# Transformer block: adaptive layer norm, causal attention and GELU MLP

A Trainium2 kernel in raw Bass, and a series of changes to it. Each change is traced through the code, then its result is given.

The kernel normalises 512-row blocks of `x`, modulates them with coefficients formed from `cond`, and multiplies them by `Wqkv` in float32 split into a high and a low part. The first three blocks run alone. After that, bodies of 40 steps compute scores, exponentials, sums and values for two groups of four heads while later blocks' Q, K and V items are formed in `psA` and stored to DRAM through the rings `qk_hl` and `vout`. TensorE forms products, the Scalar engine copies and exponentiates, the Vector engine and GpSimd split, mask, add and normalise, and the SP and Scalar queues carry the DMAs. Projection and MLP follow in 256-row blocks. All engines are separate queues in one block, ordered against one another by counted semaphores.

## The inputs

The reference program's inputs, by name, type and shape:

~~~text
x: float32 [8, 1024, 512]
cond_1024: float32 [8, 512]
L0_cond_Wqkv: float32 [512, 1536]
L0_cond_Wproj: float32 [512, 512]
L0_cond_bproj: float32 [512]
L0_cond_W1: float32 [512, 2048]
L0_cond_b1: float32 [2048]
L0_cond_W2: float32 [2048, 512]
L0_cond_b2: float32 [512]
L0_cond_g1: float32 [512]
L0_cond_be1: float32 [512]
L0_cond_g2: float32 [512]
L0_cond_be2: float32 [512]
L0_cond_Wada: float32 [512, 3072]
L0_cond_bada: float32 [3072]
~~~

## The kernel

This version passes the check below. Parts that the changes do not touch are left out, as marked.

~~~python
from contextlib import ExitStack
import concourse.bass as bass
from concourse import mybir
ALU = mybir.AluOpType
ACT = mybir.ActivationFunctionType
AX_X = mybir.AxisListType.X
F32 = mybir.dt.float32
F32R = mybir.dt.float32r
BF16 = mybir.dt.bfloat16
P = 128
EPS = 1e-5
MASKED = -1e30
LOWEST = -3e38
GH = 4
HALF = 512
QUART = 256
NCH = 20
SLOTS = NCH // 2
BODY_STEPS = 2 * NCH
BODY_SLOTS = 2 * SLOTS
ERING = 8
SRING = 2
XB = 512
NXR = XB // P
AHEAD = 3
A_TURNS = 4
A_NQK, A_NV = 8, 4
A_ITEMS = A_NQK + A_NV
A_MM = 12
A_SHARES = ((6, 0, 6), (2, 8, 2), (6, 0, 6), (1, 5, 1, 5), (2, 8, 2), (5, 1, 5, 1)) * 2
A_STORE_LAG = 2
LATE_END, HIGH_LATE, LOW_LATE, STORE_LATE = 5, 2, 3, 4
Q, K = 0, 1
HIGH = (1, 0)
LOW = (0, 1)
QK_RING = 4
V_RING = 4
TURN_AT, TURN_AFTER = (23, 29, 33, 35), (7, 9, 10, 11)
TURN_AFTER_ALONE = (7, 8, 9, 10)
SPLIT_AT, SPLIT_LAST_AT = {37: 0, 38: 1, 39: 2}, 0
LOAD_X_AT = (2, 3, 4, 5)
LN_STATS_AT, LN_AGGR_AT, LN_NORM_AT = (8, 10, 12, 14), 15, (17, 18, 19, 20)
MAX_AT = {1: (1, 3), 3: (1, 4), 5: (1, 5), 7: (1, 6), 9: (1, 7), 11: (1, 8)} | {15: (2, 0), 17: (2, 1), 19: (2, 2)}
MAX_ALONE_AT = {(1, 5): (0, 0), (1, 6): (0, 1), (1, 7): (0, 2), (1, 8): (0, 3), (1, 9): (0, 4), (2, 0): (0, 5),
                (2, 1): (0, 6), (2, 3): (0, 7), (2, 4): (0, 8), (2, 7): (1, 0), (2, 8): (1, 1), (2, 9): (1, 2)}
TURN_ALONE_AT, PLACE_ALONE_AT = (2, 6), (2, 8)
MOD_FORM_AT, MOD_TURN_AT = 7, 9
JOIN_AT, MAX_TURN_AT = 12, 14
PLACE_AT = {15: (1, 1), 1: (0, 0)}
LOAD_MAX_AT, LOAD_V_AT = 9, 12
O_COPY_AT = {10: (0, 0), 16: (0, 1), 0: (1, 2), 2: (1, 3)}
O_STORE_AT = {11: (0, 0), 17: (0, 1), 1: (1, 2), 3: (1, 3)}
LOAD_QK_AT = {8: 3, 14: 2, 18: 1}
LOAD_K0_AT, LOAD_Q0_AT = 2, 0
RA = 256
OUT_LAG = 3
ATT_AT, ATT_SPLIT_AT, BASE_AT = 0, 1, 4
INVERT_AT, INVERT_FIRST_AT = {5: (0,), 7: (1,), 14: (2,), 15: (3,)}, {6: (0,), 7: (1,), 14: (2,), 15: (3,)}
PROJECT_AT = (4, 5)
RESIDUAL_AT = (5, 6)
STATS_AT, RSTD_AT, NORM_AT, TURN2_AT, MODULATE2_AT, REST_AT = 7, 8, 9, {9: (0,), 10: (1,), 11: (2,), 12: (3,)}, 12, 15
ROWS_HI_AT, ROWS_LO_AT = 13, 14
TURN2_SECOND_AT, SOONER = {9: (0, 1), 10: (2,), 11: (3,)}, 1
FINISH_AT = OUT_LAG - 1
FIRST_LOAD_AT, FIRST_GATES_AT, FIRST_RELOAD_AT = 12, 20, 30
FIRST_PROJECT_AT, FIRST_RSTD_AT, FIRST_MODULATE_AT = (25, 26), 28, 37
FIRST_HIDDEN = 2
LAST_OUT = ((13, 0), (14, 0), (13, 1), (15, 0), (14, 1), (15, 1))
W2_SHIFT, W2_EARLY, W2_EARLY_AT = 4, 2, 36
PIECE_BODY = 13
PIECE_AT = {7: 0, 15: 1, 23: 2, 31: 3}
PIECE_LOW_LAG = 2
SMALL = sum(-(-n // 8) * 8 for n in (128, 64, 64, 32, 24, 8, 4, 4, 32, 64, 32, 128))
# ... lines 74 to 80 left out
MAXES = (
# ... lines 82 to 91 left out
NMX = len(MAXES)
MASKED_PIECES = [n for n, (_, diag) in enumerate(MAXES) if diag is not None]
def placed(chunks):
    return [(*chunk, sum(c[3] for c in chunks[:n])) for n, chunk in enumerate(chunks)]
CHUNKS = score_chunks()
DIAG = [c for c, (_, kt, q0, _) in enumerate(CHUNKS) if q0 == P * kt]
DIAG_SLOTS = [i for i in range(SLOTS) if 2 * i in DIAG]
OTHER_SLOTS = [i for i in range(SLOTS) if i not in DIAG_SLOTS]
SUM_GROUPS = {True: [(0, 1, 2), (3,), (4, 5)] + [(i,) for i in range(6, SLOTS)], False: [(i,) for i in range(SLOTS)]}
HALF_ADDED = [i for g in SUM_GROUPS[True] for i in g[1:]]
HALF_ADDS = len(HALF_ADDED)
def sum_place(h, i, with_a):
    groups = SUM_GROUPS[with_a]
    n = next(n for n, g in enumerate(groups) if i in g)
    last = groups[n - SRING][-1]
    return (h * len(groups) + n) % SRING, groups[n], last if n >= SRING else last - SLOTS
SUMS_END = {with_a: [g[-1] for g in groups] for with_a, groups in SUM_GROUPS.items()}
assert all({groups[-2][-1], groups[-1][-1]} <= set(DIAG_SLOTS) and groups[-1] == (9,) for groups in SUM_GROUPS.values())
LAST_SLOT = {CHUNKS[2 * i][0]: i for i in DIAG_SLOTS}
# ... lines 111 to 119 left out
def item_ended(s):
    at = item_at(s) if s >= 0 else None
    return at[0] if at and at[2] == A_MM and at[1] < A_MM else None
def mod_place(n, half):
    return (32 * (2 * n + half), 0, 0) if n < 2 else (32 * (n - 2), 1, 256 * half)
def wait(eng, sem, value):
    if isinstance(value, int) and value <= 0:
        return
    eng.wait_ge(sem, value)
def build(nc, x, cond, Wqkv, Wproj, bproj, W1, b1, W2, b2, g1, be1, g2, be2, Wada, bada, out):
    B, T, D = x.shape
    H, HD = 16, 32
    F = W1.shape[1]
    KT = D // P
    FT = F // P
    ROWS = B * T
    QK3 = 3 * D
    SCALE = float(HD) ** -0.5
    IPB = H // GH
    NIT = B * IPB
    NU = NIT // 2
    NXB = ROWS // XB
    NA = ROWS // RA
    NR = RA // P
    KTN = T // P
# ... lines 145 to 147 left out
    qk_dram = nc.dram_tensor("qk_split", (2, IPB, P, 2, ROWS), F32, kind="Internal").ap()
    v_dram = nc.dram_tensor("values", (ROWS, D), F32, kind="Internal").ap()
    o_dram = nc.dram_tensor("attended", (D, ROWS), F32, kind="Internal").ap()
    s_dram = nc.dram_tensor("sums", (H, ROWS), F32, kind="Internal").ap()
    mod_dram = nc.dram_tensor("modulation", (6, B, D), F32, kind="Internal").ap()
    with ExitStack() as keep:
        sems = {}
        def sem(name):
            if name not in sems:
                sems[name] = keep.enter_context(nc.semaphore(name))
            return sems[name]
        def sb(stack, name, shape, dt=F32):
            return stack.enter_context(nc.sbuf_tensor(name, shape, dt))
        def sb_full_low(stack, name, shape):
            with nc.sbuf_tensor(name + "_full", shape, F32) as full:
                pass
            return full, sb(stack, name + "_l", shape, F32R)
        def psum(stack, name, shape):
            return stack.enter_context(nc.psum_tensor(name, shape, F32))
# ... lines 167 to 179 left out
        with nc.sbuf_tensor("wada", [P, 6, KT, D], F32) as wada:
# ... lines 181 to 256 left out
        A_NLO = A_NQK
# ... lines 258 to 263 left out
        def w2_at(m):
            return (m + W2_SHIFT) % FT
        def w2_piece(t, n):
            return t[:, w2_at(2 * n):w2_at(2 * n) + 2, :]
        def mod_turned(n, k):
            at = mod_place(n, k // 2)[0]
            return psS[:, at // 32, k * B:(k + 1) * B]
        def past(eng, name):
            eng.sem_inc(sem(f"past_{name}"), 1)
        def group(u, ahead):
            i = u * 2 + ahead
            return i // IPB, i % IPB
        def score_bank(s, hp, with_a):
            n = (2 * s + hp) % (2 if with_a else 3)
            return (psT[:, n, :] if n < 2 else psA[:, 1, :]).rearrange("p (h q) -> p h q", h=2)
        def normalised(ia):
            return xn_first if isinstance(ia, int) and ia <= AHEAD else xin[:]
        def modulated(ia, k):
            return normalised(ia).rearrange("p r (k c) -> p k r c", k=KT)[:, k]
        def ended(u, s, with_a, after_a):
            if s >= 0:
                return (u + AHEAD, item_ended(s)) if with_a and item_ended(s) is not None else None
            return (u - 1 + AHEAD, item_ended(s + BODY_STEPS)) if after_a and item_ended(s + BODY_STEPS) is not None \
                else None
        def formed(u, s, lag, late, with_a, after_a):
            if (s - late) % NCH == LATE_END:
                return ended(u, s - late, with_a, after_a)
            return ended(u, s - lag, with_a, after_a) if (s - lag) % NCH != LATE_END else None
        def item_bank(n, alone):
            return n % 2 if alone and n <= TURN_AFTER_ALONE[0] else 1
        def turn_bank(ia, k, alone):
            return 1 if not alone else 0 if ia > 0 else k % 2
        def key_cols(kt, par):
            c = P * kt + (T if kt < 2 and par else 0)
            return slice(c, c + P)
        block = keep.enter_context(nc.Block())
        @block.sync
        def _(sp):
# ... lines 302 to 321 left out
            def store_gates():
                for n in (2, 5):
                    at, part, _ = mod_place(n, 0)
                    sp.wait_ge(sem("mod_ready"), n + 3)
                    past(sp, "sp")
                    sp.dma_start(mod_dram[n], mod[at:at + B, part]).then_inc(sem("mod_stored"), 16)
            def a_store(ia, n):
                sp.wait_ge(sem("a_lo_done"), ia * A_NLO + n + 1)
                past(sp, "sp")
                sp.dma_start(qk_dram[n % 2, n // 2, :, :, bass.ds(ia * XB, XB)],
                             qk_hl[:, n % QK_RING]).then_inc(qk_stored[n % QK_RING], 16)
            def o_store(u, it, n):
                i = u * 2 + it
                b, hg = i // IPB, i % IPB
                sp.wait_ge(sem("o_copied"), i * 4 + n + 1)
                past(sp, "sp")
                cols = bass.ds(b * T + QUART * (3 - n), QUART)
                sp.dma_start(o_dram[bass.ds(hg * P, P), cols], o_sb[:, n % 2, 0:QUART]).then_inc(o_stored[n % 2], 16)
                sp.dma_start(s_dram[bass.ds(hg * GH, GH), cols], o_sb[0:P:HD, n % 2, QUART:2 * QUART])\
                  .then_inc(o_stored[n % 2], 16)
            def load_rows(u, ahead, p, kind, tile, cols, done):
                b, hg = group(u, ahead)
                src = qk_dram[kind, hg].rearrange("(j c) s r -> j c s r", j=GH) if isinstance(u, int) else \
# ... lines 345 to 348 left out
                sp.dma_start(tile[2 * HD:3 * HD, :, cols].bitcast(F32),
                             src[:, :, HIGH[kind]].rearrange("j c r -> c j r")).then_inc(done[p], 16)
            def load_k(u, ahead, p):
                wait(sp, sem("scores_ready"),
# ... lines 353 to 377 left out
            def load_v(u, ahead):
                b, hg = group(u, ahead)
                for s in range(V_RING):
                    sp.wait_ge(v_stored[s], (b + 1) * (2 * A_NV // V_RING * 16))
                    past(sp, "sp")
                wait(sp, sem("pv_done"), u * BODY_SLOTS + (ahead - 1) * SLOTS)
                past(sp, "sp")
                src = v_dram[bass.ds(b * T, T)].rearrange("(k p) c -> p k c", p=P)
# ... lines 386 to 408 left out
            sp.wait_ge(sem("mod_stored"), 32)
            sp.wait_ge(sem("mod_turned"), 2)
            load_v(0, 0)
            for n in range(2, A_NQK):
# ... lines 413 to 435 left out
            def load_gate2(u, par):
                wait(sp, sem("y_added"), 2 * (u - 1) if not isinstance(u, int) or u > 0 else 0)
                load_gate(gate2[par][:], 5, u, sem("gate2_loaded"))
            def store_rows(u, par):
                sp.wait_ge(sem("y_added"), 2 * u + 2)
                sp.dma_start(out_rows[bass.ds(u * RA, RA)].rearrange("(r p) d -> p r d", p=P), x1[par][:])\
                  .then_inc(sem(f"out_stored{par}"), 16)
# ... lines 443 to 462 left out
            def w2_load(n):
                sp.dma_start(w2_piece(w2_full, n), w2_v[:, 2 * n:2 * n + 2, :]).then_inc(sem(f"w2_loaded{n}"), 16)
            def load_piece(u, q):
                n = (u - PIECE_BODY) * 4 + q
                sp.wait_ge(sem("a_formed"), NXB * A_ITEMS)
                if isinstance(u, int) and u == NU - 1:
                    src = wp_v[:, 2 * q:2 * q + 2]
# ... lines 470 to 473 left out
                sp.dma_start(dst, src).then_inc(sem(f"w1p_loaded{q}"), 16)
            def body(u, with_a, with_ln, after_a, pieces):
                last = isinstance(u, int) and u == NU - 1
                for s in range(BODY_STEPS):
# ... lines 478 to 518 left out
            o_store(NU - 1, 1, 2)
            sp.wait_ge(sem("pv_done"), NIT * SLOTS)
            for n in range(W2_EARLY, W2_PIECES // 2):
                w2_load(n)
# ... lines 523 to 544 left out
        def _(pe):
# ... lines 546 to 550 left out
            pe.wait_ge(sem("silu_ready"), 1)
            def modulation(first, end):
                for n in range(first, end):
                    pe.wait_ge(sem(f"wada_loaded{n}"), 16)
                jobs = [(n, half) for n in range(first, end) for half in range(2)] if first == 0 else \
                    [(n, None) for n in range(first, end)]
                for k in range(KT):
                    for n, half in jobs:
                        at, part, c = mod_place(n, half or 0)
                        cols = slice(0, D) if half is None else slice(256 * half, 256 * (half + 1))
                        w = cols.stop - cols.start
                        mm = pe.matmul(psT[at:at + B, part, c:c + w], sT[:, k, :], wada[:, n, k, cols],
                                       start=(k == 0), stop=(k == KT - 1), skip_group_check=True)
                mm.then_inc(sem("mod_formed"), 1)
            def mod_turn(shift, scale, ready):
                pe.wait_ge(sem("mod_ready"), ready)
                for n in (shift, scale):
                    for k in range(KT):
                        at, part, first = mod_place(n, k // 2)
                        mm = pe.transpose(mod_turned(n, k), mod[at:at + B, part, first + k % 2 * P:first + (k % 2 + 1) * P],
                                          ident[at:at + B, at:at + B])
                mm.then_inc(sem("mod_turned"), 1)
            modulation(0, 2)
            mod_turn(0, 1, 4)
            def a_turn(ia, k, alone):
                bank = turn_bank(ia, k, alone)
                if k == 0:
                    pe.wait_ge(sem("xn_ready"), ia + 1)
                if not alone:
                    pe.wait_ge(sem("a_copied"), (ia - 1) * A_ITEMS + TURN_AFTER[k])
                elif ia > 0 and k == 0:
                    pe.wait_ge(sem("a_copied"), (ia - 1) * A_ITEMS + TURN_AFTER_ALONE[0])
                elif ia > 0:
                    pe.wait_ge(sem("a_modulated"), ia * A_TURNS + k)
                elif k >= 2:
                    pe.wait_ge(sem("a_modulated"), k - 1)
                for r in range(NXR):
                    mm = pe.transpose(psA[:, bank, r * P:(r + 1) * P], normalised(ia)[:, r, k * P:(k + 1) * P], ident[:])
                mm.then_inc(sem("a_turned"), 1)
            def a_item(ia, n, first, end, alone, turns):
                bank = item_bank(n, alone)
                if first == 0:
# ... lines 593 to 596 left out
                    elif alone and n == 1:
                        pe.wait_ge(sem("a_copied"), ia * A_ITEMS)
                    elif alone and n <= TURN_AFTER_ALONE[0]:
                        pe.wait_ge(sem("a_copied"), ia * A_ITEMS + n - 1)
                    elif turns and n in TURN_AFTER:
                        pe.wait_ge(sem("a_modulated"), (ia + 1) * A_TURNS + TURN_AFTER.index(n) + 1)
                    else:
                        pe.wait_ge(sem("a_copied"), ia * A_ITEMS + n)
                for q in range(first, end):
                    k = q // 3
# ... lines 607 to 621 left out
            def max_item(u, ahead, n, masks):
                i = u * 2 + ahead
                if n == 0:
                    pe.wait_ge(max_loaded[ahead % 2], (u + ahead // 2 + 1) * 32)
                    wait(pe, sem("m_turned"), i)
                wait(pe, sem("max_reduced"), i * NMX + n)
                for qt, part, k0, w, col in placed(MAXES[n][0]):
                    for h in range(GH):
                        rows = slice(HD * h, HD * (h + 1))
                        mm = pe.matmul(psS[:, h, col:col + w], qmx[rows, ahead % 2, qt * P:(qt + 1) * P],
                                       kmx[rows, ahead % 2, k0:k0 + w], start=True, stop=True,
                                       skip_group_check=True)
                chunks, diag = MAXES[n]
                if masks and diag is not None:
                    for h in range(GH):
                        at = psS[:, h].rearrange("p (j c) -> p j c", c=P)[:, diag]
                        mm = pe.matmul(at, ident_b[:], mask_b[:].to_broadcast([P, len(chunks) if diag.step else 1, P]),
                                       start=False, stop=True, skip_group_check=True)
                mm.then_inc(sem("max_formed"), 1)
# ... lines 641 to 644 left out
            def scores(u, s, hp, with_a):
# ... lines 646 to 653 left out
                first = 2 * s + hp
                wait(pe, sem("exp_done"), u * (2 * BODY_STEPS) + (first - 1 if with_a or first < 3 else first - 2))
                bank = score_bank(s, hp, with_a)
                for d in range(2):
# ... lines 658 to 661 left out
            def added_sums(u, t, with_a):
                h, i = divmod(t, SLOTS)
                place, slots, _ = sum_place(h, i, with_a)
                pe.wait_ge(sem("added"), (u * 2 + h) * SLOTS + i + 1)
                past(pe, "pe")
                for hd in range(GH):
# ... lines 668 to 671 left out
            def values(u, t):
# ... lines 673 to 682 left out
                else:
                    pe.wait_ge(sem("exp_done"), (u * BODY_STEPS + 2 * t + 2) * 2)
                past(pe, "pe")
                for d in range(2):
# ... lines 687 to 694 left out
            def diagonal_sums(u, t):
# ... lines 696 to 700 left out
                if i in DIAG_SLOTS:
                    place, slots, _ = sum_place(h, i, with_a)
                    first = 0 if len(slots) > 1 else P
                    if first:
                        for hd in range(GH):
                            pe.matmul(psO[HD * hd:HD * (hd + 1), QUART:QUART + P], ones[:],
                                      e[:, 2 * t % ERING, hd, 0:P], start=False, stop=True, skip_group_check=True)
                    pe.wait_ge(sem("added"), it * SLOTS + i + 1)
                    past(pe, "pe")
                    for hd in range(GH):
# ... lines 711 to 767 left out
                    if last and s in FIRST_PROJECT_AT:
                        project(0, 0, FIRST_PROJECT_AT.index(s))
            for k in range(A_TURNS):
                a_turn(0, k, True)
            for ia in range(AHEAD):
                for n in range(A_ITEMS):
                    if ia == 0 and n < 2:
                        pe.wait_ge(sem("wqkv_lo"), n + 1)
                    if ia == 0 and n == A_NQK:
                        pe.wait_ge(sem("wqkv_lo_pool"), KT)
                    a_item(ia, n, 0, A_MM, True, False)
                    if (ia, n) == (0, MOD_FORM_AT):
                        modulation(2, 6)
# ... lines 781 to 800 left out
            def hidden(u, par, m):
                if m == 0:
                    pe.wait_ge(sem("rows_lo"), u + 1)
                if isinstance(u, int) and u == 0 and m == 0:
                    pe.wait_ge(sem("exp_done"), NU * BODY_STEPS * 2)
                if isinstance(u, int) and u == 0 and m == 2:
                    pe.wait_ge(sem("o_copied"), 4 * NIT)
# ... lines 808 to 858 left out
        def _(act):
# ... lines 860 to 867 left out
            for n, v in enumerate((g1, be1, g2, be2)):
                act.dma_start(gb[:, n], v).then_inc(sem("small_loaded"), 16)
            act.wait_ge(sem("cond_turned"), 1)
            act.activation(silu[:, 0], psA[:, 0, 0:KT * B], ACT.Exp, scale=-1.0).then_inc(sem("cond_exp"), 1)
            act.dma_start(b1c[:], b1).then_inc(sem("small_loaded"), 16)
            for n in range(2, 6):
                load_bada(n, None)
            def a_modulate(ia, k, alone):
                b = ia // 2
                act.wait_ge(sem("a_turned"), ia * A_TURNS + k + 1)
                ca, cb = (coef[:, w, b, k:k + 1] if isinstance(ia, int) else
                          coef[:, w, bass.ds(b, 1), k] for w in (0, 1))
                act.activation(modulated(ia, k), psA[:, turn_bank(ia, k, alone), :].rearrange("p (r c) -> p r c", c=P),
                               ACT.Identity, scale=ca, bias=cb).then_inc(sem("a_modulated"), 1)
            def a_copy(ia, n, alone):
                if n < A_NQK:
                    wait(act, qk_stored[n % QK_RING], (ia * (A_NQK // QK_RING) + n // QK_RING) * 16)
                    dst, src = qk_hl[:, n % QK_RING, LOW[n % 2]], psA[:, item_bank(n, alone), :]
                else:
                    m = n - A_NQK
                    wait(act, v_stored[m % V_RING], (ia * (A_NV // V_RING) + m // V_RING) * 16)
                    dst, src = vout[:, m % V_RING], psA[:, item_bank(n, alone), :]
                act.wait_ge(sem("a_formed"), ia * A_ITEMS + n + 1)
                act.activation(dst, src, ACT.Copy).then_inc(sem("a_copied"), 1)
            def exps(u, s, with_a):
                c = s % NCH
                w = CHUNKS[c][3]
                if s % 2 == 0:
                    wait(act, sem("pv_done"), u * BODY_SLOTS + s // 2 - 2)
                    wait(act, sem("added"), u * BODY_SLOTS + s // 2 - 3)
                for hp in range(2):
                    act.wait_ge(sem("scores_ready"), (u * BODY_STEPS + s) * 2 + hp + 1)
                    act.activation(e[:, s % ERING, 2 * hp:2 * hp + 2, 0:w], score_bank(s, hp, with_a)[:, :, 0:w],
                                   ACT.Exp, scale=SCALE).then_inc(sem("exp_done"), 1)
            def o_copy(u, it, n):
                i = u * 2 + it
                wait(act, o_stored[n % 2], i * 64 + n // 2 * 32)
                act.wait_ge(sem("pv_done"), i * SLOTS + LAST_SLOT[3 - n] + 1)
                act.activation(o_sb[:, n % 2, :], psO, ACT.Copy).then_inc(sem("o_copied"), 1)
            def piece_high(u, q):
                n = (u - PIECE_BODY) * 4 + q
# ... lines 909 to 911 left out
            def v_store(ia, n):
                m = n - A_NQK
                act.wait_ge(sem("a_copied"), ia * A_ITEMS + n + 1)
                past(act, "act")
                act.dma_start(v_dram[bass.ds(ia * XB + m * P, P)], vout[:, m]).then_inc(v_stored[m], 16)
            def place_max(u, ahead, half):
                wait(act, sem("scores_ready"),
                     u * (2 * BODY_STEPS) + (ahead - 1) * (2 * NCH) + 4 * (LAST_SLOT[2 * half] + 1))
                act.wait_ge(sem("m_turned"), u * 2 + ahead + 1)
                past(act, "act")
                act.dma_start(qst[96:97, half].rearrange("a j q -> a (j q)").bitcast(F32),
                              m_row[16 * half:16 * half + 16, :].bitcast(F32)).then_inc(m_loaded[half], 16)
            def modulate2(u, par):
                b = u // IPB
                act.wait_ge(sem("turned2"), 4 * u + 4)
                for k in range(KT):
                    ca, cb = (coef[:, w, b, k:k + 1] if isinstance(u, int) else
                              coef[:, w, bass.ds(b, 1), k] for w in (2, 3))
                    a = act.activation(a_full[par][:, k, :], a_full[par][:, k, :], ACT.Identity, scale=ca, bias=cb)
                a.then_inc(sem("y2_done"), 1)
            def w2_high(n):
                if n == 0:
                    act.wait_ge(sem("pv_done"), NIT * SLOTS - 2)
                    act.wait_ge(sem("added"), NIT * SLOTS - 2)
                if n == W2_EARLY:
                    act.wait_ge(sem("added"), NIT * SLOTS)
                act.wait_ge(sem(f"w2_loaded{n}"), 16)
                act.activation(w2_piece(w2_h, n), w2_piece(w2_full, n), ACT.Copy).then_inc(sem("w2_hi"), 1)
            def body(u, with_a, with_ln, after_a, pieces):
                last = isinstance(u, int) and u == NU - 1
                for s in range(BODY_STEPS):
# ... lines 943 to 945 left out
                        if not (isinstance(u, int) and u == 0 and h < back):
                            o_copy(u, h - back, n)
                    exps(u, s, with_a)
                    item = ended(u, s - 1, with_a, after_a)
                    if item and item[1] >= A_NQK:
                        v_store(*item)
                    if r in PLACE_AT and not (last and h + PLACE_AT[r][0] == 2):
                        place_max(u, h + PLACE_AT[r][0], PLACE_AT[r][1])
                    if with_a and item_ended(s) is not None:
                        a_copy(u + AHEAD, item_ended(s), False)
                    if with_ln and s in TURN_AT:
                        a_modulate(u + AHEAD + 1, TURN_AT.index(s), False)
                    if s in PIECE_AT and PIECE_AT[s] < pieces:
                        piece_high(u, PIECE_AT[s])
                    if last and s == FIRST_MODULATE_AT:
                        act.wait_ge(sem("small_loaded"), 5 * 16)
                        modulate2(0, 0)
            def wqkv_high(c):
                act.wait_ge(sem(f"wqkv_loaded{c}"), 16)
                cols = slice(c * D, (c + 1) * D)
                act.activation(wqkv_h[:, :, cols], wqkv[:, :, cols], ACT.Copy).then_inc(sem("wqkv_hi"), 1)
            def a_high_alone(ia, n):
                act.wait_ge(sem("a_copied"), ia * A_ITEMS + n + 1)
                act.activation(qk_hl[:, n % QK_RING, HIGH[n % 2]].bitcast(F32R), qk_hl[:, n % QK_RING, LOW[n % 2]],
                               ACT.Copy).then_inc(sem("qk_hi"), 1)
            wqkv_high(0)
            act.wait_ge(sem("coef_ready"), KT)
            for k in range(A_TURNS):
                a_modulate(0, k, True)
            for c in (1, 2):
                wqkv_high(c)
            for ia in range(AHEAD):
                for n in range(A_ITEMS):
                    a_copy(ia, n, True)
                    if n < A_NQK:
                        a_high_alone(ia, n)
                    if n > A_NQK:
                        v_store(ia, n - 1)
                    if n in TURN_AFTER_ALONE:
                        a_modulate(ia + 1, TURN_AFTER_ALONE.index(n), True)
                    if (ia, n) == PLACE_ALONE_AT:
                        place_max(0, 0, 1)
                v_store(ia, A_ITEMS - 1)
            act.wait_ge(sem("masks_ready"), 1)
            act.activation(mask_b[:], mask_q[:, 0], ACT.Copy).then_inc(sem("products_ready"), 1)
            act.wait_ge(sem("ident_ready"), 1)
            act.activation(ident_b[:], ident[:], ACT.Copy).then_inc(sem("products_ready"), 1)
            body(0, True, True, False, 0)
            for u in range(1, NU - AHEAD - 1):
# ... lines 995 to 1023 left out
        def _(dve):
            dve.memset(mx[:], LOWEST).then_inc(sem("mx_set"), 1)
            dve.wait_ge(sem("cond_exp"), 1)
            dve.tensor_scalar_add(silu[:, 0], silu[:, 0], 1.0).then_inc(sem("silu_step"), 1)
            dve.wait_ge(sem("silu_step"), 1)
            dve.reciprocal(silu[:, 1], silu[:, 0]).then_inc(sem("silu_step"), 1)
            dve.wait_ge(sem("silu_step"), 2)
            dve.tensor_tensor(sT[:].rearrange("p k b -> p (k b)"), psA[:, 0, 0:KT * B], silu[:, 1], ALU.mult)\
               .then_inc(sem("silu_ready"), 1)
            def wqkv_low(c):
                dve.wait_ge(sem("wqkv_hi"), c + 1)
                cols = slice(c * D, (c + 1) * D)
                dve.tensor_tensor(wqkv_l[:, :, cols], wqkv[:, :, cols], wqkv_h[:, :, cols].bitcast(F32),
                                  ALU.subtract).then_inc(sem("wqkv_lo"), 1)
            def modulation(part, w):
                dve.wait_ge(sem(f"bada_loaded{part}"), 4 * 16)
                dve.wait_ge(sem("mod_formed"), part + 1)
                for at in range(0, P, 32):
                    dve.tensor_tensor(mod[at:at + B, part, 0:w], psT[at:at + B, part, 0:w], bada_sb[at:at + B, part, 0:w],
                                      ALU.add).then_inc(sem("mod_ready"), 1)
            def coefficients(c, shift, scale):
                dve.wait_ge(sem("mod_turned"), c + 1)
                for k in range(KT):
                    for w in range(2):
                        dve.tensor_scalar(coef[:, 2 * c + w, :, k], mod_turned(scale, k), 1.0,
                                          gb[:, 2 * c + w, k:k + 1], ALU.add, ALU.mult).then_inc(sem("coef_step"), 1)
                dve.wait_ge(sem("coef_step"), 2 * KT * (c + 1))
                for k in range(KT):
                    dve.tensor_tensor(coef[:, 2 * c + 1, :, k], coef[:, 2 * c + 1, :, k], mod_turned(shift, k), ALU.add)\
                       .then_inc(sem("coef_ready"), 1)
            def ln_stats(ia, r):
                dve.wait_ge(sem(f"x_loaded{r}"), 16 * (ia + 1))
                dve.bn_stats(stats[:, r], xin[:, r]).then_inc(sem("ln_stats"), 1)
# ... lines 1057 to 1071 left out
            def layer_norm(ia):
                for r in range(NXR):
                    ln_stats(ia, r)
                ln_aggregate(ia)
                if ia == 0:
                    modulation(0, 256)
                for r in range(NXR):
                    normalise(ia, r)
            def a_split(ia, k):
                dve.wait_ge(sem("a_modulated"), ia * A_TURNS + k + 1)
                if not (isinstance(ia, int) and ia == 0):
                    past(dve, "dve")
                    if k < KT - 1:
                        dve.wait_ge(sem("xm_freed"), (ia - 1) * (KT - 1) + k + 1)
                    else:
                        dve.wait_ge(sem("a_formed"), ia * A_ITEMS)
                high, low = (t[:, k].rearrange("p (r c) -> p r c", c=P) for t in (xm_h, xm_l))
                dve.tensor_copy(high, modulated(ia, k)).then_inc(sem("xm_hi"), 1)
                dve.wait_ge(sem("xm_hi"), ia * KT + k + 1)
                dve.tensor_tensor(low, modulated(ia, k), high.bitcast(F32), ALU.subtract).then_inc(sem("xm_lo"), 1)
            def a_high(ia, n):
                if n < A_NQK:
                    dve.wait_ge(sem("a_copied"), ia * A_ITEMS + n + 1)
                    full = qk_hl[:, n % QK_RING, LOW[n % 2]]
                    dve.tensor_tensor(qk_hl[:, n % QK_RING, HIGH[n % 2]].bitcast(F32R), full, full, ALU.max)\
                       .then_inc(sem("qk_hi"), 1)
            def max_item(u, ahead, n, masks):
                i = u * 2 + ahead
                chunks, diag = MAXES[n]
                if n == 0:
                    wait(dve, sem("max_joined"), i)
                dve.wait_ge(sem("max_formed"), i * NMX + n + 1)
                if masks and diag is not None:
                    at = psS[:].rearrange("p h (j c) -> p h j c", c=P)[:, :, diag]
                    dve.tensor_tensor(at, at, mask_q[:].to_broadcast([P, GH, len(chunks), P]), ALU.add)\
                       .then_inc(sem("max_masked"), 1)
                    dve.wait_ge(sem("max_masked"), i * len(MASKED_PIECES) + MASKED_PIECES.index(n) + 1)
                for qt, part, _, w, col in placed(chunks):
                    reduce = dve.tensor_reduce(mx[:, part, :, qt], psS[:, :, col:col + w], AX_X, ALU.max)
                reduce.then_inc(sem("max_reduced"), 1)
            def max_join(u, ahead):
                i = u * 2 + ahead
                dve.wait_ge(sem("max_reduced"), i * NMX + NMX)
                first, second = (mx[:, part].rearrange("p h (s t) -> p s h t", s=2) for part in range(2))
                dve.tensor_tensor(mxc[:], first, second, ALU.max).then_inc(sem("max_joined"), 1)
            def max_row(u, ahead):
                i = u * 2 + ahead
# ... lines 1119 to 1122 left out
            def body(u, with_a, with_ln, after_a):
                last = isinstance(u, int) and u == NU - 1
                for s in range(BODY_STEPS):
# ... lines 1126 to 1132 left out
                    if with_ln and s in SPLIT_AT:
                        a_split(u + AHEAD + 1, SPLIT_AT[s])
                    if r in MAX_AT:
                        d, n = MAX_AT[r]
                        if not (last and h + d >= 2):
                            max_item(u, h + d, n, with_a)
                    item = formed(u, s, 1, HIGH_LATE, with_a, after_a)
                    if item:
                        a_high(*item)
                    if with_ln and s in LN_STATS_AT:
                        ln_stats(u + AHEAD + 1, LN_STATS_AT.index(s))
                    if with_ln and s == LN_AGGR_AT:
                        ln_aggregate(u + AHEAD + 1)
                    if with_ln and s in LN_NORM_AT:
                        normalise(u + AHEAD + 1, LN_NORM_AT.index(s))
            layer_norm(0)
            dve.wait_ge(sem("small_loaded"), 5 * 16)
            coefficients(0, 0, 1)
            wqkv_low(0)
            for k in range(KT):
                a_split(0, k)
            wqkv_low(1)
            dve.wait_ge(sem("mx_set"), 1)
            dve.wait_ge(sem("masks_ready"), 1)
            for ia in range(AHEAD):
                for n in range(A_ITEMS):
                    if (ia, n) in MAX_ALONE_AT:
                        max_item(0, *MAX_ALONE_AT[ia, n], True)
# ... lines 1161 to 1187 left out
            def invert(u, k):
                dve.wait_ge(sem("o_loaded"), 5 * 16 * (u + 1))
                dve.reciprocal(oin[:, 1, k], oin[:, 1, k]).then_inc(sem("sums_inverted"), 1)
# ... lines 1191 to 1248 left out
            def rows_high(u, par):
                dve.wait_ge(sem("y2_done"), u + 1)
                dve.tensor_copy(a_h[par][:], a_full[par][:]).then_inc(sem("rows_hi"), 1)
# ... lines 1252 to 1255 left out
            def hidden_high(u, m):
                dve.wait_ge(sem("gelu_done"), u * FT + m + 1)
                dve.tensor_copy(h_h[:, m % 4, :], h_full[:, m % 4, :]).then_inc(sem("h_hi"), 1)
# ... lines 1259 to 1330 left out
        def _(pool):
# ... lines 1332 to 1343 left out
            pool.wait_ge(sem("kst_set"), 1)
            def low(dst, full, high):
                return pool.tensor_tensor(dst, full, high.bitcast(F32), ALU.subtract)
            def a_rstd(ia):
                pool.wait_ge(sem("ln_veps"), ia + 1)
                pool.tensor_tensor(rstd[:], veps[:], power[:], ALU.pow).then_inc(sem("ln_rstd"), 1)
            def a_low(ia, n):
                if n < A_NQK:
                    pool.wait_ge(sem("qk_hi"), ia * A_NQK + n + 1)
                    at = qk_hl[:, n % QK_RING, LOW[n % 2]]
                    pool.tensor_tensor(at.bitcast(F32R), at, qk_hl[:, n % QK_RING, HIGH[n % 2]],
                                       ALU.subtract).then_inc(sem("a_lo_done"), 1)
            def mask(u, s):
                if s % NCH in DIAG:
                    pool.wait_ge(sem("exp_done"), (u * BODY_STEPS + s) * 2 + 2)
                    past(pool, "pool")
                    at = e[:, s % ERING, :, 0:P]
                    pool.affine_select(out=at, in_=at, compare_op=ALU.is_ge, fill=0.0, base=0,
                                       pattern=[[0, GH], [1, P]], channel_multiplier=-1).then_inc(sem("masked"), 1)
            def half_add(u, t, with_a):
                h, i = divmod(t, SLOTS)
                place, slots, _ = sum_place(h, i, with_a)
                if i != slots[0]:
                    if i in DIAG_SLOTS:
                        pool.wait_ge(sem("masked"), (u * 2 + h) * len(DIAG) + 2 * DIAG_SLOTS.index(i) + 1)
                    else:
                        pool.wait_ge(sem("exp_done"), (u * BODY_STEPS + 2 * t + 1) * 2)
                    pool.wait_ge(sem("added"), u * BODY_SLOTS + t)
                    pool.tensor_tensor(es[:, place], es[:, place], e[:, 2 * t % ERING], ALU.add)\
                        .then_inc(sem("half_added"), 1)
            def add(u, t, with_a):
                h, i = divmod(t, SLOTS)
                place, slots, last = sum_place(h, i, with_a)
                first, second, to = e[:, 2 * t % ERING], e[:, (2 * t + 1) % ERING], es[:, place]
                if i in DIAG_SLOTS:
                    pool.wait_ge(sem("masked"), (u * 2 + h) * len(DIAG) + 2 * DIAG_SLOTS.index(i) + 2)
                    first, second, to = first[:, :, P:QUART], second[:, :, 0:P], to[:, :, 0:P]
                else:
                    pool.wait_ge(sem("exp_done"), (u * BODY_STEPS + 2 * t + 2) * 2)
                if i != slots[0]:
                    pool.wait_ge(sem("half_added"), (u * 2 + h) * HALF_ADDS + HALF_ADDED.index(i) + 1)
                    if i in DIAG_SLOTS:
                        to = es[:, place, :, P:QUART]
                    pool.tensor_tensor(to, to, second, ALU.add).then_inc(sem("added"), 1)
                    return
                if last % SLOTS in DIAG_SLOTS:
                    wait(pool, sem("pv_done"), u * BODY_SLOTS + h * SLOTS + last + 1)
                else:
                    wait(pool, sem("summed"), (u * 2 + h) * len(OTHER_SLOTS) + OTHER_SLOTS.index(last) + 1)
                past(pool, "pool")
                pool.tensor_tensor(to, first, second, ALU.add).then_inc(sem("added"), 1)
            def piece_low(u, q, part):
                n = (u - PIECE_BODY) * 4 + q
                cols = slice(part * 512, (part + 1) * 512)
                pool.wait_ge(sem("w1p_hi"), n + 1)
                low(wa_l[:, bass.ds(n, 1), cols], wa[:, bass.ds(n, 1), cols], wa_h[:, bass.ds(n, 1), cols])\
                    .then_inc(sem("w1p_lo"), 1)
            def rstd_2(u):
                pool.wait_ge(sem("ln2_veps"), u + 1)
                pool.tensor_tensor(rstd2[:], veps2[:], power[:, 0:NR], ALU.pow).then_inc(sem("ln2_rstd"), 1)
            def body(u, with_a, with_ln, after_a, pieces):
                for s in range(BODY_STEPS):
                    mask(u, s)
                    if s % 2 == 0:
                        half_add(u, s // 2, with_a)
                    else:
                        add(u, s // 2, with_a)
                    item = formed(u, s, 1, LOW_LATE, with_a, after_a)
                    if item:
                        a_low(*item)
                    if with_ln and s == LN_AGGR_AT:
                        a_rstd(u + AHEAD + 1)
                    if isinstance(u, int) and u == NU - 1 and s == FIRST_RSTD_AT:
                        rstd_2(0)
                    for part in range(2):
                        q = PIECE_AT.get(s - PIECE_LOW_LAG - 2 * part)
                        if q is not None and q < pieces:
                            piece_low(u, q, part)
            a_rstd(0)
            pool.wait_ge(sem("wqkv_hi"), 3)
            for k in range(KT):
                low(wqkv_l[:, k, 2 * D:3 * D], wqkv[:, k, 2 * D:3 * D], wqkv_h[:, k, 2 * D:3 * D])\
                    .then_inc(sem("wqkv_lo_pool"), 1)
            for ia in range(AHEAD):
                for n in range(A_ITEMS):
                    if n == 3:
# ... lines 1430 to 1440 left out
            def w2_low(n):
                pool.wait_ge(sem("w2_hi"), n + 1)
                low(w2_piece(w2_l, n), w2_piece(w2_full, n), w2_piece(w2_h, n)).then_inc(sem("w2_lo"), 1)
            def hidden_low(u, m):
                pool.wait_ge(sem("h_hi"), u * FT + m + 1)
                low(h_l[:, m % 4, :], h_full[:, m % 4, :], h_h[:, m % 4, :]).then_inc(sem("h_lo"), 1)
# ... lines 1447 to 1458 left out
_INS = ['x', 'cond_1024', 'L0_cond_Wqkv', 'L0_cond_Wproj', 'L0_cond_bproj', 'L0_cond_W1', 'L0_cond_b1',
        'L0_cond_W2', 'L0_cond_b2', 'L0_cond_g1', 'L0_cond_be1', 'L0_cond_g2', 'L0_cond_be2', 'L0_cond_Wada',
        'L0_cond_bada']
_BY_PARTITION = ['L0_cond_b1', 'L0_cond_g1', 'L0_cond_be1', 'L0_cond_g2', 'L0_cond_be2']
_OUTS = [((8, 1024, 512), 'float32')]
def kernel(**inputs):
# ... lines 1465 to 1470 left out
    for name in _INS:
# ... lines 1472 to 1475 left out
        args.append(nc.dram_tensor(f"in_{name}_dram", a.shape, _mybir.dt.from_np(a.dtype), kind="ExternalInput").ap())
    for i, (shape, dtype) in enumerate(_OUTS):
        dt = _mybir.dt.from_np(_np.dtype(dtype))
        args.append(nc.dram_tensor(f"out_{i}_dram", shape, dt, kind="ExternalOutput").ap())
# ... lines 1480 to 1484 left out
~~~

## The check

Each version is built for the chip and then run in the instruction-level simulator with its race detector on. The run must end, and the outputs must be finite and agree with the reference within bounds. A version can fail by a data race (a PSUM bank conflict among them), a semaphore race, a deadlock, NaN or inf, wrong values, a read of memory that it has not written, or a refusal by the build. The simulator fills memory that was never written with NaN and refuses most reads of bytes that still belong to an earlier tile.

## Change 1, to the kernel above

~~~diff
--- before.py
+++ after.py
@@ -771,7 +771,7 @@
                 a_turn(0, k, True)
             for ia in range(AHEAD):
                 for n in range(A_ITEMS):
-                    if ia == 0 and n < 2:
+                    if ia == 0 and n < 4:
                         pe.wait_ge(sem("wqkv_lo"), n + 1)
                     if ia == 0 and n == A_NQK:
                         pe.wait_ge(sem("wqkv_lo_pool"), KT)
@@ -960,20 +960,31 @@
                     if last and s == FIRST_MODULATE_AT:
                         act.wait_ge(sem("small_loaded"), 5 * 16)
                         modulate2(0, 0)
-            def wqkv_high(c):
+            def wqkv_high(c, first=0, end=D):
                 act.wait_ge(sem(f"wqkv_loaded{c}"), 16)
-                cols = slice(c * D, (c + 1) * D)
+                cols = slice(c * D + first, c * D + end)
                 act.activation(wqkv_h[:, :, cols], wqkv[:, :, cols], ACT.Copy).then_inc(sem("wqkv_hi"), 1)
+            def coefficients(c, scale):
+                act.wait_ge(sem("small_loaded"), 4 * 16)
+                act.wait_ge(sem("mod_turned"), c + 1)
+                for k in range(KT):
+                    for w in range(2):
+                        g = gb[:, 2 * c + w, k:k + 1]
+                        act.activation(coef[:, 2 * c + w, :, k], mod_turned(scale, k), ACT.Identity, scale=g, bias=g)\
+                           .then_inc(sem("coef_step"), 1)
             def a_high_alone(ia, n):
                 act.wait_ge(sem("a_copied"), ia * A_ITEMS + n + 1)
                 act.activation(qk_hl[:, n % QK_RING, HIGH[n % 2]].bitcast(F32R), qk_hl[:, n % QK_RING, LOW[n % 2]],
                                ACT.Copy).then_inc(sem("qk_hi"), 1)
-            wqkv_high(0)
+            wqkv_high(0, 0, P)
+            coefficients(0, 1)
+            wqkv_high(1, 0, P)
             act.wait_ge(sem("coef_ready"), KT)
             for k in range(A_TURNS):
                 a_modulate(0, k, True)
-            for c in (1, 2):
-                wqkv_high(c)
+            wqkv_high(0, P, D)
+            wqkv_high(1, P, D)
+            wqkv_high(2)
             for ia in range(AHEAD):
                 for n in range(A_ITEMS):
                     a_copy(ia, n, True)
@@ -1030,9 +1041,9 @@
             dve.wait_ge(sem("silu_step"), 2)
             dve.tensor_tensor(sT[:].rearrange("p k b -> p (k b)"), psA[:, 0, 0:KT * B], silu[:, 1], ALU.mult)\
                .then_inc(sem("silu_ready"), 1)
-            def wqkv_low(c):
-                dve.wait_ge(sem("wqkv_hi"), c + 1)
-                cols = slice(c * D, (c + 1) * D)
+            def wqkv_low(high, c, first, end):
+                dve.wait_ge(sem("wqkv_hi"), high)
+                cols = slice(c * D + first, c * D + end)
                 dve.tensor_tensor(wqkv_l[:, :, cols], wqkv[:, :, cols], wqkv_h[:, :, cols].bitcast(F32),
                                   ALU.subtract).then_inc(sem("wqkv_lo"), 1)
             def modulation(part, w):
@@ -1043,7 +1054,7 @@
                                       ALU.add).then_inc(sem("mod_ready"), 1)
             def coefficients(c, shift, scale):
                 dve.wait_ge(sem("mod_turned"), c + 1)
-                for k in range(KT):
+                for k in range(KT) if c else ():
                     for w in range(2):
                         dve.tensor_scalar(coef[:, 2 * c + w, :, k], mod_turned(scale, k), 1.0,
                                           gb[:, 2 * c + w, k:k + 1], ALU.add, ALU.mult).then_inc(sem("coef_step"), 1)
@@ -1148,10 +1159,12 @@
             layer_norm(0)
             dve.wait_ge(sem("small_loaded"), 5 * 16)
             coefficients(0, 0, 1)
-            wqkv_low(0)
+            wqkv_low(1, 0, 0, P)
             for k in range(KT):
                 a_split(0, k)
-            wqkv_low(1)
+            wqkv_low(2, 1, 0, P)
+            wqkv_low(3, 0, P, D)
+            wqkv_low(4, 1, P, D)
             dve.wait_ge(sem("mx_set"), 1)
             dve.wait_ge(sem("masks_ready"), 1)
             for ia in range(AHEAD):
@@ -1420,7 +1433,7 @@
                         if q is not None and q < pieces:
                             piece_low(u, q, part)
             a_rstd(0)
-            pool.wait_ge(sem("wqkv_hi"), 3)
+            pool.wait_ge(sem("wqkv_hi"), 5)
             for k in range(KT):
                 low(wqkv_l[:, k, 2 * D:3 * D], wqkv[:, k, 2 * D:3 * D], wqkv_h[:, k, 2 * D:3 * D])\
                     .then_inc(sem("wqkv_lo_pool"), 1)
~~~

The change splits the first two thirds of `wqkv` into smaller column pieces and computes the first scale coefficients on the Scalar engine. Two things are to be checked: whether each `wqkv_lo` count awaited before `a_item` covers the columns it reads, and whether `small_loaded` at `4 * 16` proves that all four loads into `gb` have landed before `coefficients` reads it.

The Vector engine raises `wqkv_lo` in program order: 1 for Q columns 0:128, 2 for K 0:128, 3 for Q 128:512, 4 for K 128:512. `a_store` files item n under `qk_dram[n % 2, n // 2]`, 128 columns per group, so items 0 to 3 need counts 1 to 4, which `n + 1` awaits. Items 4 to 7 follow on the same queue. This place holds.

Five DMAs from the Scalar queue add 16 each to `small_loaded`: four in the loop over `(g1, be1, g2, be2)`, then `act.dma_start(b1c[:], b1)`. All are issued before `coefficients(0, 1)`, so 80 can arrive and 64 is awaited. The Trainium skill's page "DMA: Bandwidth & Descriptors" says completion is not FIFO per issuing engine. The loads of `be1`, `g2`, `be2` and `b1` alone give 4 × 16 = 64 with `g1` still in flight.

The next wait, `mod_turned`, rests on `mod_ready`, `mod_formed` and `bada_loaded0`, not on these loads. With w = 0, `g = gb[:, 2 * c + w, k:k + 1]` can then read bytes of `g1` that have not landed.

Verdict: it fails with a semaphore race.

Result: the version failed with a semaphore race.

~~~text
SemaphoreRace: Activation (I-18519) waits for semaphore $208 small_loaded >= 64, which can be met by Activation (I-18505) (incremented it to 16), Activation (I-18506) (incremented it to 32), Activation (I-18507) (incremented it to 48), Activation (I-18508) (incremented it to 64) and also by Activation (I-18506) (incremented it to 32), Activation (I-18507) (incremented it to 48), Activation (I-18508) (incremented it to 64), Activation (I-18511) (incremented it to 80): on hardware the wait may pass after either.
~~~

## Change 2, to the kernel above

~~~diff
--- before.py
+++ after.py
@@ -771,7 +771,7 @@
                 a_turn(0, k, True)
             for ia in range(AHEAD):
                 for n in range(A_ITEMS):
-                    if ia == 0 and n < 2:
+                    if ia == 0 and n < 4:
                         pe.wait_ge(sem("wqkv_lo"), n + 1)
                     if ia == 0 and n == A_NQK:
                         pe.wait_ge(sem("wqkv_lo_pool"), KT)
@@ -960,20 +960,31 @@
                     if last and s == FIRST_MODULATE_AT:
                         act.wait_ge(sem("small_loaded"), 5 * 16)
                         modulate2(0, 0)
-            def wqkv_high(c):
+            def wqkv_high(c, first=0, end=D):
                 act.wait_ge(sem(f"wqkv_loaded{c}"), 16)
-                cols = slice(c * D, (c + 1) * D)
+                cols = slice(c * D + first, c * D + end)
                 act.activation(wqkv_h[:, :, cols], wqkv[:, :, cols], ACT.Copy).then_inc(sem("wqkv_hi"), 1)
+            def coefficients(c, scale):
+                act.wait_ge(sem("small_loaded"), 5 * 16)
+                act.wait_ge(sem("mod_turned"), c + 1)
+                for k in range(KT):
+                    for w in range(2):
+                        g = gb[:, 2 * c + w, k:k + 1]
+                        act.activation(coef[:, 2 * c + w, :, k], mod_turned(scale, k), ACT.Identity, scale=g, bias=g)\
+                           .then_inc(sem("coef_step"), 1)
             def a_high_alone(ia, n):
                 act.wait_ge(sem("a_copied"), ia * A_ITEMS + n + 1)
                 act.activation(qk_hl[:, n % QK_RING, HIGH[n % 2]].bitcast(F32R), qk_hl[:, n % QK_RING, LOW[n % 2]],
                                ACT.Copy).then_inc(sem("qk_hi"), 1)
-            wqkv_high(0)
+            wqkv_high(0, 0, P)
+            coefficients(0, 1)
+            wqkv_high(1, 0, P)
             act.wait_ge(sem("coef_ready"), KT)
             for k in range(A_TURNS):
                 a_modulate(0, k, True)
-            for c in (1, 2):
-                wqkv_high(c)
+            wqkv_high(0, P, D)
+            wqkv_high(1, P, D)
+            wqkv_high(2)
             for ia in range(AHEAD):
                 for n in range(A_ITEMS):
                     a_copy(ia, n, True)
@@ -1030,9 +1041,9 @@
             dve.wait_ge(sem("silu_step"), 2)
             dve.tensor_tensor(sT[:].rearrange("p k b -> p (k b)"), psA[:, 0, 0:KT * B], silu[:, 1], ALU.mult)\
                .then_inc(sem("silu_ready"), 1)
-            def wqkv_low(c):
-                dve.wait_ge(sem("wqkv_hi"), c + 1)
-                cols = slice(c * D, (c + 1) * D)
+            def wqkv_low(high, c, first, end):
+                dve.wait_ge(sem("wqkv_hi"), high)
+                cols = slice(c * D + first, c * D + end)
                 dve.tensor_tensor(wqkv_l[:, :, cols], wqkv[:, :, cols], wqkv_h[:, :, cols].bitcast(F32),
                                   ALU.subtract).then_inc(sem("wqkv_lo"), 1)
             def modulation(part, w):
@@ -1043,7 +1054,7 @@
                                       ALU.add).then_inc(sem("mod_ready"), 1)
             def coefficients(c, shift, scale):
                 dve.wait_ge(sem("mod_turned"), c + 1)
-                for k in range(KT):
+                for k in range(KT) if c else ():
                     for w in range(2):
                         dve.tensor_scalar(coef[:, 2 * c + w, :, k], mod_turned(scale, k), 1.0,
                                           gb[:, 2 * c + w, k:k + 1], ALU.add, ALU.mult).then_inc(sem("coef_step"), 1)
@@ -1148,10 +1159,12 @@
             layer_norm(0)
             dve.wait_ge(sem("small_loaded"), 5 * 16)
             coefficients(0, 0, 1)
-            wqkv_low(0)
+            wqkv_low(1, 0, 0, P)
             for k in range(KT):
                 a_split(0, k)
-            wqkv_low(1)
+            wqkv_low(2, 1, 0, P)
+            wqkv_low(3, 0, P, D)
+            wqkv_low(4, 1, P, D)
             dve.wait_ge(sem("mx_set"), 1)
             dve.wait_ge(sem("masks_ready"), 1)
             for ia in range(AHEAD):
@@ -1420,7 +1433,7 @@
                         if q is not None and q < pieces:
                             piece_low(u, q, part)
             a_rstd(0)
-            pool.wait_ge(sem("wqkv_hi"), 3)
+            pool.wait_ge(sem("wqkv_hi"), 5)
             for k in range(KT):
                 low(wqkv_l[:, k, 2 * D:3 * D], wqkv[:, k, 2 * D:3 * D], wqkv_h[:, k, 2 * D:3 * D])\
                     .then_inc(sem("wqkv_lo_pool"), 1)
~~~

The change splits the first two thirds of `wqkv` into smaller column pieces and moves the first scale coefficients to the Scalar engine, behind `small_loaded` at `5 * 16`. Two things are to be checked: whether that wait proves every load into `gb` landed before `coefficients` reads it, and whether each `wqkv_hi` and `wqkv_lo` count covers the columns its waiter reads.

Five DMAs add 16 each to `small_loaded`: four into `gb[:, n]` and one into `b1c`, 80 in all. At `5 * 16` none has an increment outstanding, and the Trainium skill's page "DMA: Bandwidth & Descriptors" takes a DMA's full 16 as proof that its data landed. The Scalar engine then adds 4 * 2 = 8 to `coef_step`. The Vector engine, whose own loop is empty for c = 0, awaits `2 * KT * (c + 1)` = 8 before reading `coef` or `psS`. `scale=g, bias=g` gives g * (1 + scale), the replaced expression.

The Scalar engine raises `wqkv_hi` in order: 1 for Q 0:128, 2 for K 0:128, 3 for Q 128:512, 4 for K 128:512, 5 for V. The `wqkv_low` calls await 1 to 4 for those same slices, and GpSimd awaits 5 for `2 * D:3 * D`.

`wqkv_lo` climbs in the same order. By `qk_dram[n % 2, n // 2]`, items 0 to 3 need pieces 1 to 4 and await `n + 1`; items 4 to 7 lie inside pieces 3 and 4, already awaited on that queue.

Verdict: it passes the check.

Result: the version passed the check.

## Change 3, on top of change 2

~~~diff
--- before.py
+++ after.py
@@ -572,12 +572,12 @@
                 mm.then_inc(sem("mod_turned"), 1)
             modulation(0, 2)
             mod_turn(0, 1, 4)
-            def a_turn(ia, k, alone):
+            def a_turn(ia, k, alone, exps=0):
                 bank = turn_bank(ia, k, alone)
                 if k == 0:
                     pe.wait_ge(sem("xn_ready"), ia + 1)
                 if not alone:
-                    pe.wait_ge(sem("a_copied"), (ia - 1) * A_ITEMS + TURN_AFTER[k])
+                    pe.wait_ge(sem("exp_done"), exps)
                 elif ia > 0 and k == 0:
                     pe.wait_ge(sem("a_copied"), (ia - 1) * A_ITEMS + TURN_AFTER_ALONE[0])
                 elif ia > 0:
~~~

The change gives `a_turn` a parameter `exps`, defaulting to 0, and makes its non-alone branch wait on `exp_done` for that value instead of on `a_copied`. Two things are to be checked: whether the `exps` its callers supply orders the transposes into `psA` bank 1 after the `a_copy` reading that bank, and whether every such `exp_done` count is reachable when `a_turn` waits.

The diff adds `exps=0` to the signature and alters no call. The calls were written for three arguments, so in every body that turns a block the line reads `pe.wait_ge(sem("exp_done"), 0)`. In body 0 the block turned is `ia` = 4, and `turn_bank(4, 0, False)` is 1. The version it starts from waited there for `a_copied` >= 3 * 12 + 7 = 43, the copy of item 6 of block 3 out of `psA[:, 1]`, so TensorE issues that item before this turn.

`a_item(3, 6)` itself waits for `a_copied` at `ia * A_ITEMS + n` = 42, the copies of items 0 to 5. Its last matmul raises `a_formed` to 43, and the Scalar engine's `a_copy(3, 6)` begins reading bank 1. In `a_turn(4, 0, False)` TensorE then waits for `xn_ready`, raised for the block's normalised rows, and for zero; neither follows that copy. The transposes can write `psA[:, bank, r * P:(r + 1) * P]` across all 128 partitions of that same bank during the read.

The second place holds trivially, since zero is met at the start; it orders nothing. The Trainium skill's PSUM page calls such a meeting an unarbitrated bank collision, and item 6 can also be overwritten before it is copied.

Verdict: it fails with a data race.

Result: the version failed with a data race.

~~~text
PsumBankConflict: PSUM bank conflict (core 0): PE WRITE(psA) and the earlier Activation READ(psA) both use PSUM bank 7, partitions 0-31, and nothing orders them: the earlier instruction is Activation instruction #178 and engine PE is only synchronized with Activation instructions through #177. Two engines may not access one 2048-byte PSUM bank within the same 32-partition quadrant at the same time, reads included and whether or not their bytes overlap (here partitions 0-127 on Activation and 0-127 on PE): the bank is one single-ported RAM per partition and the hardware does not arbitrate. On trn2 the NEFF runs to completion and NRT reports TRAINIUM_NC_ERROR_TYPE_PSUM_COLLISION (NRT_EXEC_COMPLETED_WITH_ERR, code 1004), a colliding read can return corrupted data and a colliding Activation or DVE write is mostly dropped; measured for every pairing of a PE write, an Activation read or write and a DVE read or write in one block, clean across quadrants and across banks. Order the two with a semaphore wait, or put them on different banks. (neuron-cc's scheduler fences such pairs, in a pass concourse does not run; Tile serializes the accesses to each PSUM bank.)
[cut]
~~~
